# A change to a kernel

A Trainium2 kernel in raw Bass. Each change is traced through the code before it is run; then its result is given, and at the end why.

## The inputs

From the reference program:

~~~python
kernel_name = 'mk_xattn_ffn_d2_seqx_r4_27e445'
~~~

The reference program's inputs, by name, type and shape:

~~~text
x: float32 [4, 512, 256]
ctx_1024: float32 [4, 1601, 256]
mask_Bx1xSxS2_ik1: int32 [4, 1, 512, 1601]
L0_xattn_Wq: float32 [256, 256]
L0_xattn_bq: float32 [256]
L0_xattn_Wk: float32 [256, 256]
L0_xattn_bk: float32 [256]
L0_xattn_Wv: float32 [256, 256]
L0_xattn_bv: float32 [256]
L0_ffn_w_q: float32 [256, 512]
L0_ffn_w_k: float32 [256, 512]
L0_ffn_w_gate: float32 [256, 64]
L0_ffn_value_experts: float32 [8, 8, 256, 64]
L0_ffn_output_experts: float32 [8, 8, 64, 256]
L1_xattn_wq_w: float32 [256, 256]
L1_xattn_wq_b: float32 [256]
L1_xattn_wk_w: float32 [256, 256]
L1_xattn_wk_b: float32 [256]
L1_xattn_wv_w: float32 [256, 256]
L1_xattn_wv_b: float32 [256]
L1_xattn_fo_w: float32 [256, 256]
L1_xattn_fo_b: float32 [256]
L1_ffn_gate_weight: float32 [32, 256]
L1_ffn_gate_up_proj: float32 [32, 384, 256]
L1_ffn_down_proj: float32 [32, 256, 192]
~~~

## The kernel

This version passes the check below. Parts that the changes do not touch are left out, as marked.

~~~python
from contextlib import ExitStack, contextmanager
import numpy as np
import concourse.bass as bass
from concourse import mybir
ALU = mybir.AluOpType
ACT = mybir.ActivationFunctionType
AX_X = mybir.AxisListType.X
F32 = mybir.dt.float32
BF16 = mybir.dt.bfloat16
I32 = mybir.dt.int32
P = 128
NB, S, D = 4, 512, 256
SK = 1601
NT = S // P
# ... lines 15 to 35 left out
ED, KD = 32, 8
# ... lines 37 to 54 left out
class Build:
# ... lines 56 to 58 left out
    def sb(self, ctx, name, shape, dt=F32):
        return ctx.enter_context(self.nc.sbuf_tensor(name, shape, dt))
# ... lines 61 to 110 left out
def norm_part_gpsimd(g, n, part, r):
    m = n.memory
    t = (slice(0, NT - 1), slice(NT - 1, NT))[part]
    g.wait_ge(n.aggr, NT * r + (NT - 1, NT)[part])
    g.tensor_scalar(m.var[:, t], m.mv[:, t, 1], EPS, None, ALU.add).then_inc(n.var, 1)
    g.wait_ge(n.var, 2 * r + part + 1)
    g.tensor_tensor(m.rstd[:, t], m.var[:, t], m.minus_half[:, t], ALU.pow).then_inc(n.rstd, 1)
def norm_tensor(pe, k, n, xn, bank=0):
    for t in range(NT):
        pe.wait_ge(n.normed, t + 1)
        for c in range(NC):
            mm = pe.transpose(k.ps[:, bank + c, t * P:(t + 1) * P], xn[:, t, c * P:(c + 1) * P], k.ident[:, :])
    mm.then_inc(n.turned, 1)
def turned_scalar(act, k, n, xT, bank=0):
    act.wait_ge(n.turned, 1)
    k.nc.scalar.copy(xT[:, 0, :], k.ps[:, bank, :]).then_inc(n.xT_a, 1)
def turned_vector(v, k, n, xT, bank=0):
    v.wait_ge(n.turned, 1)
    v.tensor_copy(xT[:, 1, :], k.ps[:, bank + 1, :]).then_inc(n.xT_v, 1)
def turned_wait(eng, n):
    eng.wait_ge(n.xT_a, 1)
    eng.wait_ge(n.xT_v, 1)
def setup(k, A):
    nc = k.nc
    ones_done, sel_done, loaded, eps_done = (k.sem(x) for x in ("set_zero", "set_sel", "set_weights", "set_eps"))
    numbered = k.sem("set_numbers")
    with nc.Block(no_gpsimd_drain=True) as block:
        @block.gpsimd
        def _(g):
            number = k.xr[:, :, TOKEN:ROW].bitcast(I32)
            for half in range(2):
                g.iota(number[half * P // 2:(half + 1) * P // 2], pattern=[[1, NT], [0, 1]], base=SPARE,
                       channel_multiplier=NT).then_inc(numbered, 1)
                g.wait_ge(numbered, half + 1)
            g.iota(k.token[:, :], pattern=[[P, NT]], base=0, channel_multiplier=1).then_inc(numbered, 1)
            g.wait_ge(numbered, 3)
            g.memset(k.ident[:, :], 0.0).then_inc(ones_done, 1)
            g.memset(k.identb[:, :], 0.0).then_inc(ones_done, 1)
            g.memset(k.causal[:, :], 0.0).then_inc(ones_done, 1)
            g.memset(k.sel[:, :, :], 0.0).then_inc(ones_done, 1)
            g.memset(k.onesb[:, :], 1.0).then_inc(ones_done, 1)
            g.memset(k.before[:, :], 0.0).then_inc(ones_done, 1)
            g.wait_ge(ones_done, 6)
            g.affine_select(out=k.before[:, :], in_=k.before[:, :], compare_op=ALU.is_ge, fill=1.0, base=0,
                            pattern=[[-1, P]], channel_multiplier=1).then_inc(sel_done, 1)
            for m in (k.ident, k.identb):
                g.affine_select(out=m[:, :], in_=m[:, :], compare_op=ALU.not_equal, fill=1.0, base=0,
                                pattern=[[-1, P]], channel_multiplier=1).then_inc(sel_done, 1)
            g.affine_select(out=k.causal[:, :], in_=k.causal[:, :], compare_op=ALU.is_ge, fill=MASKED, base=0,
                            pattern=[[-1, P]], channel_multiplier=1).then_inc(sel_done, 1)
            for part in range(3):
                g.wait_ge(sel_done, 4 + part)
                v = k.sel[:, :, :].rearrange("p e (a i) -> p e a i", a=2)
                g.affine_select(out=v, in_=v, compare_op=ALU.not_equal, fill=1.0, base=-EB * part,
                                pattern=[[-1, EB], [-3 * EB, 2], [0, DB]], channel_multiplier=1).then_inc(sel_done, 1)
            g.wait_ge(sel_done, 7)
        @block.vector
        def _(v):
            v.memset(k.xr[:, :, 0:TOKEN], 0.0).then_inc(eps_done, 1)
            for m in k.norm_memory.values():
                v.memset(m.minus_half[:, :], -0.5).then_inc(eps_done, 1)
            for e in range(EB):
                v.memset(k.desc[:, e:e + 1], float(EB - e)).then_inc(eps_done, 1)
            v.memset(k.gp[:, :, :], 0.0).then_inc(eps_done, 1)
            for e in range(ED):
                v.memset(k.base[:, e:e + 1], float(NSLOT - CAP * e)).then_inc(eps_done, 1)
            v.memset(k.carry[:, :], 0.0).then_inc(eps_done, 1)
        @block.sync
        def _(sp):
            weights = list(k.weights(A))
            for i, (dst, src) in enumerate(weights[:FIRST_WEIGHTS]):
                sp.dma_start(dst, src).then_inc(loaded, 16)
                if i == 0:
                    for c in range(NC):
                        sp.dma_start(k.ctxTA[:, c], A["ctxT"][0, c * P:(c + 1) * P]).then_inc(k.ld_ctxT, 16)
            sp.dma_start(k.xx[0][:, :, :], A["x"][0].rearrange("(t p) d -> p t d", p=P)).then_inc(k.ld_x, 16)
            k.late_weights = weights[FIRST_WEIGHTS:]
            sp.wait_ge(loaded, 16 * FIRST_WEIGHTS)
def scatter_row(g, k, i, t, done):
    j = t * KD + i
    g.indirect_dma_start(out=k.table[:, :], out_offset=bass.IndirectOffsetOnAxis(
        ap=k.slot[:, j:j + 1], axis=0), in_=k.xr[:, t, :], in_offset=None,
        bounds_check=NSLOT - 1, oob_is_err=False).then_inc(done, 16)
def scatter_rows(g, k, choice, done):
    for t in range(NT):
        scatter_row(g, k, choice, t, done)
class Route:
    def __init__(self, k, own, name, xT=None):
        self.k = k
        self.n = NormSems(k, "nd", f"{name}_nd")
        (self.l_mm, self.l_top, self.l_sub, self.exped, self.top8, self.out8, self.picked, self.den, self.rden,
         self.weight, self.counted, self.pos_done, self.carried, self.shifted, self.placed, self.keyed, self.sorted,
         self.slotted, self.token, self.moved, self.kept) = (
            k.sem(f"{name}_{x}") for x in (
                "l_mm", "l_top", "l_sub", "exped", "top8", "out8", "picked", "den", "rden", "weight", "counted",
                "pos", "carried", "shifted", "placed", "keyed", "sorted", "slotted", "token", "moved", "kept"))
        self.x = k.xr[:, :, 0:D]
        self.xT = k.sb(own, f"{name}_xT", [P, NC, S]) if xT is None else xT
        self.lmax = k.sb(own, f"{name}_lmax", [P, NT])
        self.dn = k.sb(own, f"{name}_dn", [P, 2, NT])
        self.best = k.sb(own, f"{name}_best", [P, NT, KD])
        self.selb = k.sb(own, f"{name}_selb", [P, NT, ED], BF16)
        self.nearest = k.sb(own, f"{name}_nearest", [P, NT, KD])
        self.logit, self.e, self.rest, self.pos, self.far, self.place, self.key = (
            k.sb(own, f"{name}_{x}", [P, NT, ED]) for x in ("logit", "e", "rest", "pos", "far", "place", "key"))
    def keep(self, sp, b):
        sp.dma_start(self.k.total[S * b:S * (b + 1)].rearrange("(t p) d -> p t d", p=P), self.x).then_inc(self.kept, 16)
    def logits(self, pe, bank):
        k = self.k
        for t in range(NT):
            for c in range(NC):
                mm = pe.matmul(k.ps[:, bank, t * ED:(t + 1) * ED], self.xT[:, c, t * P:(t + 1) * P], k.wgD[:, c, :],
                               start=c == 0, stop=c == NC - 1)
        mm.then_inc(self.l_mm, 1)
    def shift(self, v, bank, r=0):
        ps = self.k.ps[:, bank, 0:NT * ED].rearrange("p (t e) -> p t e", e=ED)
        v.wait_ge(self.l_mm, r + 1)
        v.tensor_reduce(self.lmax[:, :], ps, AX_X, ALU.max).then_inc(self.l_top, 1)
        v.wait_ge(self.l_top, r + 1)
        v.tensor_tensor(self.logit[:, :, :], ps, self.lmax[:, :].unsqueeze(2).to_broadcast([P, NT, ED]),
                        ALU.subtract).then_inc(self.l_sub, 1)
    def exponentials(self, act, r=0):
        act.wait_ge(self.l_sub, r + 1)
        self.k.nc.scalar.activation(self.e[:, :, :], self.logit[:, :, :], ACT.Exp).then_inc(self.exped, 1)
    def choose(self, v, r=0):
        k = self.k
        v.wait_ge(self.exped, r + 1)
        for t in range(NT):
            v.max(self.best[:, t, :], self.e[:, t, :]).then_inc(self.top8, 1)
        for t in range(NT):
            v.wait_ge(self.top8, NT * r + t + 1)
            v.match_replace(self.rest[:, t, :], self.best[:, t, :], self.e[:, t, :], -1.0).then_inc(self.out8, 1)
        v.wait_ge(self.out8, NT * (r + 1))
        v.tensor_scalar(self.selb[:, :, :], self.rest[:, :, :], 0.0, None, ALU.is_lt).then_inc(self.picked, 1)
        v.tensor_reduce(self.dn[:, 0, :], self.best[:, :, :], AX_X, ALU.add).then_inc(self.den, 1)
        v.wait_ge(self.den, r + 1)
        v.reciprocal(self.dn[:, 1, :], self.dn[:, 0, :]).then_inc(self.rden, 1)
        v.wait_ge(self.rden, r + 1)
        v.tensor_tensor(k.xr[:, :, WEIGHT:TOKEN], self.e[:, :, :], self.dn[:, 1, :].unsqueeze(2).to_broadcast([P, NT, ED]),
                        ALU.mult).then_inc(self.weight, 1)
    def counts(self, pe, bank, r=0):
        k = self.k
        at = lambda t: k.ps[:, bank, (NT + t) * ED:(NT + t + 1) * ED]
        pe.wait_ge(self.picked, r + 1)
        for t in range(NT + 1):
            for i in range(min(t, NT)):
                mm = pe.matmul(at(t), k.onesb[:, :], self.selb[:, i, :], start=i == 0, stop=t == NT and i == NT - 1)
            if t < NT:
                mm = pe.matmul(at(t), k.before[:, :], self.selb[:, t, :], start=t == 0, stop=True)
        mm.then_inc(self.counted, 1)
    def places(self, v, bank, r=0):
        k = self.k
        wide = [P, NT, ED]
        v.wait_ge(self.counted, r + 1)
        ps = k.ps[:, bank, NT * ED:2 * NT * ED].rearrange("p (t e) -> p t e", e=ED)
        v.tensor_tensor(self.pos[:, :, :], ps, k.carry[:, :].unsqueeze(1).to_broadcast(wide), ALU.add).then_inc(self.pos_done, 1)
        v.wait_ge(self.pos_done, r + 1)
        v.tensor_tensor(k.carry[:, :], k.carry[:, :], k.ps[:, bank, 2 * NT * ED:(2 * NT + 1) * ED], ALU.add).then_inc(self.carried, 1)
        v.tensor_tensor(self.far[:, :, :], k.base[:, :].unsqueeze(1).to_broadcast(wide), self.pos[:, :, :],
                        ALU.subtract).then_inc(self.shifted, 1)
        v.wait_ge(self.shifted, r + 1)
        v.scalar_tensor_tensor(self.place[:, :, :], self.pos[:, :, :], float(CAP), self.far[:, :, :], ALU.is_lt,
                               ALU.mult).then_inc(self.placed, 1)
        v.wait_ge(self.placed, r + 1)
        v.scalar_tensor_tensor(self.key[:, :, :], self.rest[:, :, :], 0.0, self.place[:, :, :], ALU.is_lt,
                               ALU.mult).then_inc(self.keyed, 1)
        v.wait_ge(self.keyed, r + 1)
        for t in range(NT):
            v.max(self.nearest[:, t, :], self.key[:, t, :]).then_inc(self.sorted, 1)
# ... lines 280 to 1403 left out
    banks, before, masks, jobs, count, whole = [], [], [], {}, {"act": 0, "dve": 0}, set()
# ... lines 1405 to 1459 left out
def attention_c(k, A):
# ... lines 1461 to 1483 left out
        _, _, _, reader, before, all_of_it = JOBS[name]
        eng.wait_ge((freed_a, freed_v)[reader == "v"], before + (reads or all_of_it))
    with ExitStack() as own:
# ... lines 1487 to 1615 left out
        def _(g):
# ... lines 1617 to 1657 left out
            def scatters(b, first, n):
                for j in range(first, first + n):
                    scatter_row(g, k, j // NT, j % NT, k.scattered)
            def beside(b, a, i):
                if i == 5:
                    values_of(NG * b + a + 1)
                if b >= 1:
# ... lines 1665 to 1671 left out
                    if (a, i) == (2, 2):
                        g.wait_ge(r.slotted, b)
                        g.wait_ge(k.scattered, 16 * (ZFILL + NB + 2) + 16 * NT * KD * (b - 1))
# ... lines 1675 to 1925 left out
        def _(v):
# ... lines 1927 to 1965 left out
            def finish(b, half):
                filled_by(v, ("f", b, half))
                v.wait_ge(xb_done, b + 1)
                if half == 0:
                    v.wait_ge(k.scattered, 16 * (ZFILL + NB + 2) + 16 * NT * KD * b)
# ... lines 1971 to 2002 left out
                        head(b + 1)
                    if g == 1 and u == 17 and b >= 1:
                        r.shift(v, bank_of(("logits", b - 1)), b - 1)
                    if g == 1 and u == 20 and b >= 1:
                        r.choose(v, b - 1)
                    if g == 1 and u == 26 and b >= 1:
                        r.places(v, bank_of(("counts", b - 1)), b - 1)
                if G + 1 < NGB:
                    split_maxima(G + 1)
                    maxima_rows(G + 1)
            for u in range(GH * NKT * (NGB - 1), GH * NKT * NGB):
                i, h = divmod(u - GH * NKT * (NGB - 1), GH)
                if MASKS[u][0] == "dve":
                    bank_free(v, FREE[u])
                    v.tensor_copy(ps[0:KW[i], BANKS[u], :], maskT[0:KW[i], i, :]).then_inc(mask_v, 1)
                if (i, h) == (3, 3):
                    outputs(NGB - 2)
            outputs(NGB - 1)
            v.wait_ge(xb_done, NB)
            v.wait_ge(r.n.normed, NT * (NB - 1))
            for t in range(NT + 1):
                if t < NT:
                    v.wait_ge(f_last, t // 2 + 1)
                    v.tensor_tensor(k.xl[:, t, :], ps[:, LAST + t // 2, t % 2 * D:(t % 2 + 1) * D], xb[:, (NB - 1) % 2, t, :], ALU.add).then_inc(x_last, 1)
                if t >= 1:
                    v.wait_ge(x_last, t)
                    v.bn_stats(r.n.memory.stats[:, t - 1, :], k.xl[:, t - 1, :]).then_inc(r.n.stats, 1)
            for t in range(NT):
                v.wait_ge(r.n.stats, NT * (NB - 1) + t + 1)
                v.bn_aggr(r.n.memory.mv[:, t, :], r.n.memory.stats[:, t, :]).then_inc(r.n.aggr, 1)
def experts(k, A, out):
    nc, ps = k.nc, k.ps
    ld_w = [k.sem(f"e_ld_w{i}") for i in range(NW)]
    ld = [k.sem(f"e_ld{i}") for i in range(NE)]
    ld_sum = [k.sem(f"e_ld_sum{b}") for b in range(NB)]
    (r_turned, r_ev, turned, bT_ev, g_mm, u_mm, silu, h_done, d_mm, o_ev, copied, summed, warm) = (
        k.sem("e_" + x) for x in ("r_turned", "r_ev", "turned", "bT_ev", "g_mm", "u_mm", "silu", "h", "d_mm", "o_ev",
                                  "copied", "summed", "warm"))
    F2 = FD - P
    ROUTED = 16 * (ZFILL + NB + 2) + 16 * NT * KD * (NB - 1)
    HALF = [e % 2 for e in range(ED)]
    BEFORE = [e // 2 for e in range(ED)]
    COMING = [min(ED, PRE + e) for e in range(ED + 1)]
    LOGIT, XT = 5, 6
    TURN, GATE, UP, OUT = 0, 2, 4, ((6, 7), (1, 5))
    with ExitStack() as own:
        r = Route(k, own, "r")
        turns = r.xT[:, :, :].rearrange("p c s -> p (c s)").rearrange("p (a c s) -> p a c s", a=2, c=NC)
        at, n = 2 * NC * FD, 2 * NC * FD + 2 * D
        w = k.sb(own, "e_w", [P, NW - KEPT - 4, n])
        ring = k.we + [m[:, i * n:(i + 1) * n] for m in (k.masks, k.keys0) for i in range(2)]
        ring += [w[:, i] for i in range(NW - KEPT - 4)]
        def weights(e):
            return ring[e % NW]
        def up(e):
            return weights(e)[:, 0:at].rearrange("p (c n) -> p c n", c=NC)
        def down(e, j):
            return weights(e)[:, at + j * D:at + (j + 1) * D]
        buf = k.sb(own, "e_buf", [P, NE, 2, ROW])
        cuts = [0, 2 * NC * CAP, 4 * NC * CAP, 4 * NC * CAP + 2 * CAP, 4 * NC * CAP + 2 * CAP + 2 * P]
        bT, sg, hT, hT2 = (k.raw[:, i:j] for i, j in zip(cuts, cuts[1:]))
        bT = bT.rearrange("p (a c s) -> p a c s", a=2, c=NC)
        sg = sg.rearrange("p (a i s) -> p a i s", a=2, i=2)
        hT = hT.rearrange("p (a s) -> p a s", a=2)
        hT2 = hT2.rearrange("p (a s) -> p a s", a=2)
        o = k.sb(own, "e_o", [P, NO, 2, D])
        sums = k.sb(own, "e_sums", [P, 2, NB, NT, D])
        scrap = k.sb(own, "e_scrap", [P, 1])
        block = own.enter_context(nc.Block())
        def landed(eng, e):
            eng.wait_ge(k.added[HALF[e]], 32 * (BEFORE[e] + 1))
        @block.gpsimd
        def _(g):
            m = r.n.memory
            g.tensor_scalar(m.var[:, :], m.mv[:, :, 1], EPS, None, ALU.add).then_inc(r.n.var, 1)
            g.wait_ge(r.n.var, 1)
            g.tensor_tensor(m.rstd[:, :], m.var[:, :], m.minus_half[:, :], ALU.pow).then_inc(r.n.rstd, 1)
            g.wait_ge(k.scattered, ROUTED)
            r.tokens(g)
            g.wait_ge(r.slotted, 1)
            g.wait_ge(r.weight, 1)
# ... lines 2084 to 2089 stand in the diff
                if BEFORE[e]:
                    g.wait_ge(k.added[HALF[e]], 32 * BEFORE[e])
                for s in range(2):
                    g.indirect_dma_start(out=(k.total, k.odd)[HALF[e]][:, :], out_offset=bass.IndirectOffsetOnAxis(
                        ap=buf[:, e % NE, s, TOKEN:ROW].bitcast(I32), axis=0), in_=o[:, e % NO, s, :], in_offset=None,
                        bounds_check=SPARE + CAP - 1, oob_is_err=True, compute_op=ALU.add).then_inc(k.added[HALF[e]], 16)
        @block.sync
        def _(sp):
            def load_weights(e):
                if e >= NW:
                    sp.wait_ge(d_mm, e - NW + 1)
                sp.dma_start(weights(e), A["D_w"][e]).then_inc(ld_w[e % NW], 16)
            sp.dma_start(k.total[S * (NB - 1):S * NB].rearrange("(t p) d -> p t d", p=P), k.xl[:, :, :]).then_inc(r.kept, 16)
            for e in range(KEPT, COMING[0]):
                load_weights(e)
            sp.wait_ge(k.scattered, ROUTED)
            for e in range(ED):
                if e < KD:
                    sp.wait_ge(k.last[e], 16 * NT)
                if e >= NE:
                    landed(sp, e - NE)
                sp.dma_start(buf[:, e % NE], k.table[e * CAP:(e + 1) * CAP].rearrange("(p s) d -> p s d", p=P)).then_inc(ld[e % NE], 16)
                for i in range(COMING[e], COMING[e + 1]):
                    load_weights(i)
            for half, total in enumerate((k.total, k.odd)):
                sp.wait_ge(k.added[half], 32 * HALF.count(half))
                for b in range(NB):
                    sp.dma_start(sums[:, half, b], total[S * b:S * (b + 1), :].rearrange(
                        "(p t) d -> p t d", p=P)).then_inc(ld_sum[b], 16)
            for b in range(NB):
                sp.wait_ge(summed, b + 1)
                sp.dma_start(out[b].rearrange("(p t) d -> p t d", p=P), sums[:, 0, b]).then_inc(copied, 16)
            sp.wait_ge(copied, 16 * NB)
        @block.tensor
        def _(pe):
            for half in range(2):
                for t in range(2 * half, 2 * half + 2):
                    pe.wait_ge(r.n.normed, t + 1)
                    for c in range(NC):
                        mm = pe.transpose(ps[:, XT + half, c * 2 * P + t % 2 * P:c * 2 * P + (t % 2 + 1) * P],
                                          r.x[:, t, c * P:(c + 1) * P], k.ident[:, :])
                mm.then_inc(r_turned, 1)
            for t in range(NT):
                if t % 2 == 0:
                    pe.wait_ge((r.n.xT_a, r.n.xT_v)[t // 2], 1)
                for c in range(NC):
                    mm = pe.matmul(ps[:, LOGIT, t * ED:(t + 1) * ED], turns[:, t // 2, c, t % 2 * P:(t % 2 + 1) * P],
                                   k.wgD[:, c, :], start=c == 0, stop=c == NC - 1)
            mm.then_inc(r.l_mm, 1)
            r.counts(pe, LOGIT)
            def turn(e):
                pe.wait_ge(ld[e % NE], 16 * (e // NE + 1))
                if e >= 1:
                    pe.wait_ge(bT_ev, e)
                for c in range(NC):
                    for s in range(2):
                        mm = pe.transpose(ps[:, TURN, c * CAP + s * P:c * CAP + (s + 1) * P],
                                          buf[:, e % NE, s, c * P:(c + 1) * P], k.ident[:, :])
                mm.then_inc(turned, 1)
            def out_of(e):
                pe.wait_ge(h_done, 3 * (e + 1))
                if e >= 2:
                    pe.wait_ge(o_ev, 2 * (e - 1))
                for s in range(2):
                    pe.matmul(ps[:, OUT[e % 2][s], 0:D], hT[:, e % 2, s * P:(s + 1) * P], down(e, 0), start=True, stop=False)
                for s in range(2):
                    mm = pe.matmul(ps[:, OUT[e % 2][s], 0:D], hT2[s * F2:(s + 1) * F2, e % 2, :],
                                   down(e, 1)[s * F2:(s + 1) * F2, :], start=False, stop=True)
                mm.then_inc(d_mm, 1)
            turn(0)
            pe.wait_ge(k.loaded_late, 16 * (3 + KEPT))
            for e in range(ED):
                if e >= KEPT:
                    pe.wait_ge(ld_w[e % NW], 16 * (e // NW + (e % NW >= KEPT)))
                pe.wait_ge(bT_ev, e + 1)
                if e >= 2:
                    pe.wait_ge(h_done, 3 * (e - 1))
                for bank, half, cols, done in ((GATE + e % 2, 0, 0, None), (GATE + e % 2, 1, 2 * P, g_mm), (UP, 0, P, u_mm)):
                    if done is u_mm and e >= 1:
                        pe.wait_ge(h_done, 3 * (e - 1) + 1)
# ... lines 2170 to 2172 left out
                    if done:
                        mm.then_inc(done, 1)
# ... lines 2175 to 2227 left out
class Row(Build):
    def __init__(self, nc, ctx):
# ... lines 2230 to 2251 left out
        self.before = sb("before", [P, P], BF16)
# ... lines 2253 to 2255 left out
        self.slot = sb("slot", [P, NT * KD], I32)
# ... lines 2257 to 2273 left out
        self.last = [ctx.enter_context(nc.semaphore(f"last{i}")) for i in range(KD)]
# ... lines 2275 to 2377 left out
~~~

## The check

Each version is built for the chip and then run in the instruction-level simulator with its race detector on. The run must end, and the outputs must be finite and agree with the reference within bounds. A version can fail by a data race, a semaphore race, a deadlock, NaN or inf, wrong values, a read of memory that it has not written, or a refusal by the build. The simulator fills memory that was never written with NaN and refuses most reads of bytes that still belong to an earlier tile.

## Change 1, to the kernel above

~~~diff
--- before.py
+++ after.py
@@ -2084,6 +2084,8 @@
             g.wait_ge(r.n.normed, NT)
             for i in range(KD):
                 scatter_rows(g, k, i, k.last[i])
+                if i + 1 < KD:
+                    g.wait_ge(k.last[i], 16 * (NT - 1))
             g.wait_ge(r.kept, 16)
             for e in range(ED):
                 g.wait_ge(o_ev, 2 * (e + 1))
~~~

### Trace

1. The diff has one hunk, in the `gpsimd` block of `experts`. After `scatter_rows(g, k, i, k.last[i])` it adds, for `i + 1 < KD`, `g.wait_ge(k.last[i], 16 * (NT - 1))`. It touches the semaphores `k.last[0]` to `k.last[6]` and the Pool queue. No buffer, bank, shape or index changes.

2. Numbers: `S = 512` and `P = 128` give `NT = 4`, and `KD = 8`. `scatter_rows` runs `for t in range(NT): scatter_row(g, k, choice, t, done)`. Each `scatter_row` issues one `g.indirect_dma_start(...)` ending in `.then_inc(done, 16)`. So `k.last[i]` gets four increments of 16, a total of 64, and the new wait asks for 48.

3. Can the wait hang? For i = 0, Pool issues four scatters and then waits for 48. Their offsets in `k.slot` and the normalised values and weights in the rows of `k.xr` were already covered by the Pool waits on `r.slotted`, `r.weight` and `r.n.normed` before the loop. The scatters need nothing later from Pool. The total of 64 exceeds 48, so the threshold is reached. Trip i = 3 has the same form on `k.last[3]`. For i = 7 the condition `8 < 8` is false and no wait is added. No deadlock follows.

4. Does the delay block another engine? SP waits `sp.wait_ge(k.last[e], 16 * NT)`, which is 64, for e = 0 to 7, and then loads from `k.table`. Pool later waits on `r.kept` at 16, which SP raises through the store of `k.xl` issued before these waits. Pool then waits on `o_ev`, which depends on those loads, and every scatter has been issued by then. The added wait only makes the scatters later; no cycle appears.

5. Is data left less protected? The consumer of `k.table` on SP keeps its wait for all 64, and no line of the hunk releases a buffer. The writes of group i + 1 use other columns, `j = t * KD + i`, of `k.slot`. No previous wait was weakened, so a new data race does not come from this line.

6. Which increments meet 48? When Pool reaches the wait for i = 0, the four scatters t = 0 to 3 are all issued and none has been waited for. Is the state at 48 determined? It would be if the DMAs completed in issue order. The Trainium skill's page on DMA says that DMAs through the same engine or queue are not ordered in completion, and that each participating SDMA engine posts its own +1. It adds that when DMAs in flight share a semaphore, a threshold may be passed before an earlier one has landed, because a later one fills the count. So 48 can be made by t = 0, 1, 2, by t = 1, 2, 3, or by fractions of all four.

7. Does any printed line force an order among the four? Inside `scatter_rows` there is no wait between trips, and `scatter_row` contains none. A wait of 64 would have only one meaning; 48 out of 64 has several. The same holds at i = 1, at i = 3 and at i = 6, each on its own semaphore.

8. Do other printed partial counts share this trait? `n.aggr` is waited at `NT * r + NT - 1`, but its increments come from `bn_aggr` on VectorE, whose queue the skill describes as strict FIFO. For DMA, `k.added[HALF[e]]` is waited at `32 * BEFORE[e]` before the next pair is issued, so that count is full. `ld[e % NE]` has one semaphore per slot, and a slot is refilled only after `landed(sp, e - NE)`. `k.last` at 64 is full. In Pool's wait on `k.added[HALF[e]]`, the waits on `ld[e % NE]` and SP's waits on `k.last`, a DMA count is waited on as the whole of what is outstanding; the new wait is not of that kind.

9. Could the wait be harmless because nothing reads what it guards? For values it is: Pool merely continues with the next scatters, whose results do not depend on which three finished. The check, however, also fails a wait that different increments can meet, whatever the data do. The first such wait comes right after the first four scatters, before any output is formed.

10. Weighing: deadlock, data race and wrong values are closed by steps 3 to 5. The fault that remains is the wait at 48 with four unordered increments of 16 outstanding, present on the first trip. The forecast is a semaphore race; the remaining doubt is whether the detector treats one queue's increments as ordered.

Verdict before the run: it fails with a semaphore race (chance of passing: 14 in 100).

### Result

The version failed with a semaphore race.

~~~text
SemaphoreRace: Pool (I-18355) waits for semaphore $103 last0 >= 48, which can be met by Pool (I-18343) (incremented it to 16), Pool (I-18346) (incremented it to 32), Pool (I-18349) (incremented it to 48) and also by Pool (I-18346) (incremented it to 32), Pool (I-18349) (incremented it to 48), Pool (I-18352) (incremented it to 64): on hardware the wait may pass after either.
~~~

## Trying a fix

Step 6 found it: last0 >= 48 is g.wait_ge(k.last[i], 16 * (NT - 1)) at i = 0, met by I-18343, I-18346, I-18349 or by I-18346, I-18349, I-18352. The repair must count all NT scatters, 64, keeping the pause between groups.

~~~diff
--- before.py
+++ after.py
@@ -2086,5 +2086,5 @@
                 scatter_rows(g, k, i, k.last[i])
                 if i + 1 < KD:
-                    g.wait_ge(k.last[i], 16 * (NT - 1))
+                    g.wait_ge(k.last[i], 16 * NT)
             g.wait_ge(r.kept, 16)
             for e in range(ED):
~~~

Each k.last[i] receives exactly four increments of 16, so 64 can be met only by all of them, at i = 0 to 6 alike. The four scatters are issued before the wait and need nothing later from Pool, so no deadlock appears. SP already waits for the same 64. Pool only issues later groups after more has landed; no buffer or value changes. A second fault hidden behind the first is unlikely. Chance of passing: 96 in 100.

The patched version passed the check.

The run confirms that a wait for all 64 on each `k.last[i]` passes the check; nothing was timed, and the patched version was not run on a chip. The patch cures the fault in the one line that held it and keeps the pause between groups. It gives up the overlap that 48 allowed: the next group's first scatter can no longer be issued while a scatter of the present group is outstanding. The printed code shows no other place to mend.

## Why change 1 failed

The rule is that a threshold must have one meaning: with DMAs in flight on one semaphore, a partial count can be filled by a later DMA before an earlier one has landed, as the Trainium skill's DMA page says. In the printed lines, only SP waited on `k.last` before the change, for the full count.

By the printed code only the checker objects. The 48 guards no read: SP keeps its own full wait, `sp.wait_ge(k.last[e], 16 * NT)`, in front of load e from `k.table` for e = 0 to 7, so an early pass would merely let Pool issue its next scatters sooner (not run).

The trace in hindsight. The forecast was right, and by the right cause. Steps 6 and 7 decided it, and both hold. Step 9 rightly separated the harmless data from the check's objection. Step 4's remark that `o_ev` depends on the loads rests on left-out lines, since the increments of `o_ev` are not printed; the patched version ran to its end with a longer wait at the same place, so no deadlock arose there. The doubt left in step 10, whether the detector takes one queue's DMA increments as ordered, is settled: for these indirect DMAs on Pool it does not.

To carry over. When a wait is added behind several DMAs that raise one semaphore and are all still in flight, check that its threshold is the full sum of their increments, added to what the semaphore already held; a smaller one can be met by different sets of them, even on a single issuing queue.
